# Patch embedding, latent attention, then attention through four routed heads per image

A Trainium2 kernel in raw Bass, and a series of changes to it. Each change is traced through the code, then its result is given.

The kernel embeds and normalises 17 tokens for each of 128 images, runs a 16-head attention over latent keys and values, and then sends each image through four of sixteen heads. The second attention runs in `NV` = 10 groups of `GU` = 14 tiles, each group in two halves of `GR` = 7 tiles. For each group TensorE gathers tokens, projects them, forms scores and applies weights; ScalarE and VectorE empty PSUM, split values into high and low fp16 parts and compute the softmax; GpSimd copies the high keys to the lower partitions with `keys_twice`, splits the softmax weights and spreads them into `bd`. Most group buffers have two slots chosen by `v % 2`. Counting semaphores alone order the engines, and most waits of this part name a count computed from the group and, where there is one, the half.

## The inputs

The reference program's inputs, by name, type and shape:

~~~text
x: float32 [128, 3, 64, 64]
cls_tok: float32 [1, 1, 256]
L0_tok_W: float32 [256, 768]
L0_tok_b: float32 [256]
L0_tok_pos_emb: float32 [16, 256]
L0_attn_wq: float32 [256, 256]
L0_attn_wk_a: float32 [64, 256]
L0_attn_wk_b: float32 [256, 64]
L0_attn_wv_a: float32 [64, 256]
L0_attn_wv_b: float32 [256, 64]
L0_attn_wo: float32 [256, 256]
L0_ffn_Wq: float32 [256, 1024]
L0_ffn_bq: float32 [1024]
L0_ffn_Wk: float32 [256, 1024]
L0_ffn_bk: float32 [1024]
L0_ffn_Wv: float32 [256, 1024]
L0_ffn_bv: float32 [1024]
L0_ffn_Wr: float32 [256, 16]
L0_ffn_br: float32 [16]
L0_ffn_Wo: float32 [256, 256]
L0_ffn_bo: float32 [256]
~~~

## The kernel

This version passes the check below. Parts that the changes do not touch are left out, as marked.

~~~python
from contextlib import ExitStack
import concourse.bass as bass
from concourse import mybir
ALU = mybir.AluOpType
ACT = mybir.ActivationFunctionType
AX_X = mybir.AxisListType.X
F32 = mybir.dt.float32
F16 = mybir.dt.float16
I32 = mybir.dt.int32
P = 128
B = 128
D = 256
KT = D // P
NPATCH = 16
NTOK = NPATCH + 1
PDIM = 768
PKT = PDIM // P
NH1, HD1 = 16, 16
NE, HD2 = 16, 64
NSLOT = 4
EPS = 1e-5
BANK = 512
QROW = 32
IPG = P // QROW
NGRP = B // IPG
CHUNKS = [[0]] + [[4 * c + 1 + i for i in range(4)] for c in range(NPATCH // 4)]
UG = 2
UI = UG * IPG
NU = NGRP // UG
HH = NH1 // 2
ROWH = HH * NTOK
TP = IPG
NTILE = (B * NSLOT + NE * (TP - 1)) // TP
GR = 7
GU = 2 * GR
PU = GU * TP
NV = NTILE // GU
NPAIR = NTILE * TP
assert NV * GU == NTILE
TCOL = TP * NTOK
SLOTS = 3 * GR
WHEAD = 2 * KT * 192
PITCH = QROW * HD2
XS, WS = 16.0, 64.0
ROUND = 2.0 ** 23
CONSTS = {}
_at = 0
CST_FIRST = 0
for _name, _n in (("ident", P), ("own_head", HH), ("even", 1), ("odd", 1), ("eps", 1), ("eps_scaled", 1), ("cos", D), ("sin", D),
# ... lines 50 to 53 left out
    if _name == "sin":
        CST_FIRST = _at
NCONST = _at
def free(ap, *dims):
    return bass.AP(ap.tensor, ap.offset, [tuple(ap.ap[0])] + [tuple(d) for d in dims])
def flat(ap):
    return ap.rearrange("p a b -> p (a b)")
def build(nc, a, out, pair_rows):
    with ExitStack() as ctx:
        padded_rows = nc.dram_tensor("padded_rows", (NPAIR * QROW, HD2), F32, kind="Internal").ap()
        wsplit = nc.dram_tensor("wsplit", (NE, P, WHEAD), F16, kind="Internal").ap()
        def sb(name, cols, dt=F32):
            return ctx.enter_context(nc.sbuf_tensor(name, [P, cols], dt))
        def sem(name):
            return ctx.enter_context(nc.semaphore(name))
# ... lines 69 to 76 left out
        bd = r1[:, _bd:_bd + 2 * GU * P].bitcast(F16).rearrange("p (u x g n) -> p u x g n", u=2, x=2, g=GU)
        _og = _bd + 2 * GU * P
        og = r1[:, _og:_og + NSLOT * NTOK * HD2].rearrange("p (s n) -> p s n", s=NSLOT)
        og2 = r1[:, 0:NTOK * D].rearrange("p (n d) -> p n d", n=NTOK)
        wst = r1[:, 0:4 * 1536].rearrange("p (s n) -> p s n", s=4)
        r2 = sb("r2", 6144)
        tokw = r2[:, 0:PKT * D].rearrange("p (k d) -> p k d", k=PKT)
        xn = r2[:, 1536:1536 + 8 * D].rearrange("p (r d) -> p r d", r=8)
        xnT = r2[:, 3584:3584 + 2 * KT * 512].rearrange("p (u k n) -> p u k n", u=2, k=KT)
        latk = r2[:, 5632:6144]
        v2 = r2[:, 0:1792].bitcast(F16).rearrange("p (u x g d) -> p u x g d", u=2, x=2, g=GU)
        o2 = r2[:, 1792:3584].rearrange("p (u g d) -> p u g d", u=2, g=GU)
        p2 = r2[:, 3584:4480].rearrange("p (u g q) -> p u g q", u=2, g=GU)
        p2T = r2[:, 4480:5376].rearrange("p (u g q) -> p u g q", u=2, g=GU)
        r3 = sb("r3", 2 * 2 * B * NTOK + B * QROW)
        qr = r3[:, 0:2 * B * NTOK].rearrange("p (f n) -> p f n", f=2)
        oT = qr
        kr = r3[:, 4352:8704].rearrange("p (f n) -> p f n", f=2)
        lat = r3[:, 8704:8704 + B * QROW]
        p1 = lat[:, 0:2048].rearrange("p (u b q) -> p u b q", u=2, b=32)
        p1T = lat[:, 2048:4096].rearrange("p (u b q) -> p u b q", u=2, b=32)
        _xg = 2 * KT * PU * QROW
        xg = r3[:, 0:_xg].bitcast(F16).rearrange("p (u k n) -> p u k n", u=2, k=2 * KT)
# ... lines 100 to 144 left out
        msumT = sb("msumT", KT * P)[:, :].rearrange("p (k n) -> p k n", k=KT)
        rt = r2[:, 2048:3584]
        warm = sb("warm", 1)
        idx = sb("idx", NSLOT, I32)
        heads = sb("heads", NTILE, I32)
        ps = ctx.enter_context(nc.psum_tensor("ps", [P, 8 * BANK], F32))
        def bank(i, lo=0, hi=BANK):
            return ps[:, i * BANK + lo:i * BANK + hi]
# ... lines 153 to 167 left out
        picked = sem("picked")
        bd_ready = sem("bd_ready")
        ps_clear = sem("ps_clear")
        lat_clear = sem("lat_clear")
# ... lines 172 to 182 left out
        rotated = sem("rotated")
        proj_in = sem("proj_in")
        proj_act = sem("proj_act")
        proj_dve = sem("proj_dve")
        lat_in = sem("lat_in")
        lat_ready = sem("lat_ready")
        latk_ready = sem("latk_ready")
        v_in = sem("v_in")
        v_act = sem("v_act")
# ... lines 192 to 240 left out
        k2_low = sem("k2_low")
        k2_twice = sem("k2_twice")
        v2_low = sem("v2_low")
        pT_high = sem("pT_high")
# ... lines 245 to 268 left out
        def turned_pairs(c):
            return sum(-(-len(x) // 2) for x in CHUNKS[:c + 1])
        NPROJ = 4 * len(CHUNKS)
        HALF_PROJ = NPROJ // 2
        def pair_rows_of(v, j):
            return bass.AP(padded_rows.tensor, (v * PU + j) * PITCH, [(HD2, QROW), (IPG * PITCH, GU), (1, HD2)])
        LATE = 5 * 16
        FIRST_PART = 3
        def slot_of(t):
            return t % SLOTS
# ... lines 279 to 291 left out
        BATCHES = [list(range(n, min(n + 4, NTOK))) for n in range(0, NTOK, 4)]
        WO_BANKS = 6
        OG_FIRST = 4
        NFILL = 8
        FILL_ACT = [0, 2, 4, 6, 7]
        FILL_DVE = [1, 3, 5]
# ... lines 298 to 301 left out
        def _(sp):
# ... lines 303 to 340 left out
            def heads_of(v):
                _, head = nc.values_load_multi_w_load_instructions(
                    heads[0:1, GU * v:GU * v + GU], engines=(mybir.EngineType.SP,), min_val=0, max_val=NE - 1,
                    skip_runtime_bounds_check_because="the head of a tile, and no more than NE - 1")
                return head
            def weights_in(head, at):
# ... lines 347 to 368 left out
            STORES = ((0, 4), (4, 8), (8, 12), (12, 15), (15, 17))
# ... lines 370 to 374 left out
        def _(pool):
            pool.memset(lat, 0.0).then_inc(lat_clear, 1)
            pool.memset(braw[:, :], 0.0).then_inc(b_clear, 1)
            pool.wait_ge(ld["tokb"], 16)
# ... lines 379 to 381 left out
            def rotate(w, i):
# ... lines 383 to 385 left out
                pool.tensor_tensor(w[:, 0, :], w[:, 0, :], w[:, 1, :], ALU.add).then_inc(rotated, 1)
            for n in CHUNKS[1]:
                bias(n)
            pool.wait_ge(ld["cst"], 16)
# ... lines 390 to 394 left out
            pool.wait_ge(ld["pos1"], 16)
            for c in CHUNKS[2:]:
                for n in c:
                    bias(n)
# ... lines 399 to 437 left out
            pool.wait_ge(ld["late"], LATE)
            def add_bias(n):
                pool.tensor_tensor(h[:, n, :], h[:, n, :], bo[:, :], ALU.add).then_inc(hbo_ready, 1)
            def biased(v):
                return min(NTOK, max(0, 2 * (v - 1)))
            def keys_twice(v, r):
                pool.wait_ge(k2_ready, 2 * v + r + 1)
                if v >= 2:
                    pool.wait_ge(s2_done, 2 * (v - 1))
                if v == 0 and r == 0:
                    pool.wait_ge(xg_clear, 4)
                    pool.wait_ge(bd_clear, 2)
                elif r == 0 and biased(v):
                    pool.wait_ge(hbo_ready, biased(v))
                elif r == 0 and v >= 2:
                    pool.wait_ge(bd_ready, 4 * (v - 1))
                else:
                    pool.wait_ge(k2_twice, 2 * v + r)
                lo, n = GR * TCOL * r, GR * TCOL
                pool.tensor_copy(k2[0:HD2, v % 2, lo:lo + n], k2[HD2:P, v % 2, lo:lo + n]).then_inc(k2_twice, 1)
            def split_weights(v):
                pool.wait_ge(p2T_ready, v + 1)
                used = lambda x: free(p2Tx[:, v % 2, x], (QROW, GU), (1, NTOK))
                full = free(p2T[:, v % 2], (QROW, GU), (1, NTOK))
                if v >= 2:
                    pool.wait_ge(bd_ready, 4 * (v - 1))
                pool.wait_ge(k2_twice, min(2 * v + 4, 2 * NV))
                pool.tensor_copy(used(0), full).then_inc(pT_high, 1)
                pool.wait_ge(pT_high, v + 1)
                pool.tensor_tensor(used(1), full, used(0), ALU.subtract).then_inc(pT_low, 1)
            def block_diagonal(v, r, x):
                if x:
                    pool.wait_ge(pT_low, v + 1)
                elif v >= 2:
                    pool.wait_ge(pv2_done, 2 * (v - 2) + r + 1)
                pool.tensor_tensor(free(bd[:, v % 2, x, GR * r, :], (P, GR), (QROW, IPG), (1, NTOK)),
                                   free(p2Tx[:, v % 2, x, GR * r], (QROW, GR), (0, IPG), (1, NTOK)),
                                   free(quad[:, :], (0, GR), (1, IPG), (0, NTOK)), ALU.mult).then_inc(bd_ready, 1)
            pool.wait_ge(made, 2)
            def block_diagonals(v, r):
                for x in range(2):
                    block_diagonal(v, r, x)
            for v in range(NV):
                keys_twice(v, 0)
                keys_twice(v, 1)
                if v >= 1:
                    split_weights(v - 1)
                    block_diagonals(v - 1, 0)
                    block_diagonals(v - 1, 1)
                for n in range(biased(v), biased(v + 1)):
                    add_bias(n)
            split_weights(NV - 1)
            block_diagonals(NV - 1, 0)
            block_diagonals(NV - 1, 1)
            for i in range(2):
                pool.wait_ge(o2_stored[i], len(range(i, NV, 2)) * IPG * 16)
            pool.wait_ge(idx_ready, 1)
            for s in range(NSLOT):
                pool.indirect_dma_start(og[:, s, :], None, padded_rows,
                                        bass.IndirectOffsetOnAxis(ap=idx[:, s:s + 1], axis=0))\
                    .then_inc(og_ready[s], 16)
        @block.scalar
        def _(act):
            def turned(c, k):
                i = (turned_pairs(c - 1) if c else 0) + k
                act.wait_ge(xn_turned, i + 1)
                if c >= 2:
                    act.wait_ge(proj_in, 4 * (c - 2) + 2)
                    act.wait_ge(lat_in, c - 1)
                n = min(2, len(CHUNKS[c]) - 2 * k) * P
                nc.scalar.activation(free(xnT[:, c % 2, 0, 2 * P * k:], (512, KT), (1, n)),
                                     free(bank(2 + k), (256, KT), (1, n)), ACT.Copy).then_inc(xnT_ready, 1)
            def project_out(r):
                act.wait_ge(proj_in, r + 1)
                chunk = CHUNKS[r // 4]
                nc.scalar.activation(free((qr if r % 4 < 2 else kr)[:, r % 2, chunk[0]:], (1, len(chunk)), (NTOK, B)),
                                     free(bank(4 + r % 4), (P, len(chunk)), (1, P)), ACT.Copy).then_inc(proj_act, 1)
            act.wait_ge(ld["cst"], 16)
            act.wait_ge(lat_clear, 1)
            def deviation(n):
                act.wait_ge(mv_ready, n + 1)
                nc.scalar.activation(sd[:, n:n + 1], mv[:, n, 1:2], ACT.Sqrt, bias=const("eps")).then_inc(sd_ready, 1)
            def latents_out(c):
                chunk = CHUNKS[c]
                act.wait_ge(lat_in, c + 1)
                for g in range(UG):
                    nc.scalar.activation(
                        free(lat[:, chunk[0] + P * g:], (1, len(chunk)), (QROW * UI, NU), (QROW, IPG)),
                        free(bank(2, g), (P, len(chunk)), (UI, NU), (UG, IPG)), ACT.Copy).then_inc(lat_ready, 1)
            def split_high(s):
                act.wait_ge(ld[f"w{s}"], 16)
# ... lines 529 to 531 left out
            deviation(0)
            for c in range(1, len(CHUNKS) + 1):
                positions = CHUNKS[c] if c < len(CHUNKS) else []
                for n in positions[:3]:
                    deviation(n)
                    if n == positions[0] and c >= 2:
                        project_out(4 * (c - 2) + 2)
                for k in range(-(-len(CHUNKS[c - 1]) // 2)):
                    turned(c - 1, k)
                for n in positions[3:]:
# ... lines 542 to 544 left out
                project_out(4 * (c - 1))
                latents_out(c - 1)
                if c == 2:
                    split_high(0)
# ... lines 549 to 554 left out
            nc.scalar.activation(wb[:, :], braw[:, :], ACT.Copy, scale=WS).then_inc(b_high, 1)
            project_out(4 * (len(CHUNKS) - 1) + 2)
            def v1_out(r):
                act.wait_ge(v_in, r + 1)
# ... lines 559 to 619 left out
            def fill_out(v, f):
                at = NFILL * v + f
                act.wait_ge(fill_done, at + 1)
                if v >= 2 and f == 0:
                    act.wait_ge(v2_in, 2 * (v - 1))
                    act.wait_ge(qk_done, 2 * (v - 1))
                first, n = fill_tokens(f)
                nc.scalar.activation(free(xg[:, v % 2, f // 2, first:], (QROW, PU), (1, n)),
                                     free(bank(fill_bank(at)), (1, PU), (PU, n)), ACT.Copy).then_inc(fill_act, 1)
            def q_out(v, r):
                act.wait_ge(qk_done, 2 * v + r + 1)
                if v < 2:
                    act.wait_ge(gap_clear, 1)
                else:
                    act.wait_ge(s2_done, 2 * (v - 1))
                    act.wait_ge(q2_low, 2 * (v - 1))
                nc.scalar.activation(free(q2[0:HD2, v % 2, GR * r, :], (P, GR), (QROW, IPG), (1, NTOK)),
                                     free(bank(2 + r)[0:HD2], (TCOL, GR), (NTOK, IPG), (1, NTOK)), ACT.Copy,
                                     scale=1 / (XS * WS)).then_inc(q2_ready, 1)
            def k_high(v, r):
                act.wait_ge(qk_done, 2 * v + r + 1)
                if v >= 2:
                    act.wait_ge(s2_done, 2 * (v - 1))
                    act.wait_ge(k2_twice, 2 * (v - 1))
                lo, n = GR * TCOL * r, GR * TCOL
                nc.scalar.activation(k2[HD2:P, v % 2, lo:lo + n], bank(2 + r, 0, n)[HD2:P], ACT.Copy,
                                     scale=1 / (XS * WS)).then_inc(k2_ready, 1)
            def v_out(v, r):
                act.wait_ge(v2_in, 2 * v + r + 1)
                if v >= 2:
                    act.wait_ge(pv2_done, 2 * (v - 1))
                    act.wait_ge(v2_low, 2 * (v - 1))
                nc.scalar.activation(free(v2[:, v % 2, 0, GR * r, :], (1, GR * HD2)), bank(4, 0, GR * HD2), ACT.Copy,
                                     scale=1 / (XS * WS)).then_inc(v2_ready, 1)
            def pick(v):
                act.wait_ge(s2_done, 2 * (v + 1))
                if v >= 2:
                    act.wait_ge(p2T_ready, v - 1)
                    act.wait_ge(rs2_ready, v - 1)
                for j in range(IPG):
                    rows = slice(QROW * j, QROW * j + QROW)
                    nc.scalar.activation(free(p2[rows, v % 2, 0, :], (GR * QROW, 2), (QROW, GR), (1, NTOK)),
                                         free(bank(5, NTOK * j)[rows], (BANK, 2), (TCOL, GR), (1, NTOK)),
                                         ACT.Copy).then_inc(picked, 1)
            def exponent(v):
                act.wait_ge(sub2_done, v + 1)
                nc.scalar.activation(p2[:, v % 2, :, 0:NTOK], p2[:, v % 2, :, 0:NTOK], ACT.Exp,
                                     scale=HD2 ** -0.5).then_inc(exp2_done, 1)
            for f in FILL_ACT:
                fill_out(0, f)
            for v in range(NV):
                def next_fill(f):
                    if v + 1 < NV:
                        fill_out(v + 1, f)
                q_out(v, 0)
                k_high(v, 0)
                next_fill(0)
                if v >= 1:
                    pick(v - 1)
                v_out(v, 0)
                next_fill(2)
                if v >= 1:
                    exponent(v - 1)
                q_out(v, 1)
                k_high(v, 1)
                next_fill(4)
                v_out(v, 1)
                next_fill(6)
                next_fill(7)
            pick(NV - 1)
            exponent(NV - 1)
            act.wait_ge(ld["late"], LATE)
            nc.scalar.activation(free(wo2x[:, 0, 0, :], (1, KT * D)), free(wo2[:, 0, :], (1, KT * D)), ACT.Copy,
# ... lines 693 to 697 left out
            for k in range(KT):
# ... lines 699 to 704 left out
                for i, batch in enumerate(BATCHES):
                    e = len(BATCHES) * k + i
                    act.wait_ge(og_turned, e + 1)
                    if k == 1 and i >= 2:
                        act.wait_ge(wo2_done, BATCHES[i - 2][-1] + 1)
                    n = P * len(batch)
# ... lines 711 to 713 left out
        def _(dve):
# ... lines 715 to 729 left out
                    c = (n - 8 + 3) // 4
                    dve.wait_ge(xn_turned, turned_pairs(c))
                dve.tensor_scalar(xn[:, n % 8, :], h[:, n, :], mv[:, n, 0:1], rstd[:, n:n + 1],
                                  ALU.subtract, ALU.mult).then_inc(xn_ready, 1)
            def project_out(r):
                dve.wait_ge(proj_in, r + 1)
                chunk = CHUNKS[r // 4]
                dve.tensor_copy(free((qr if r % 4 < 2 else kr)[:, r % 2, chunk[0]:], (1, len(chunk)), (NTOK, B)),
                                free(bank(4 + r % 4), (P, len(chunk)), (1, P))).then_inc(proj_dve, 1)
            def latents_out(c):
                dve.wait_ge(lat_ready, UG * (c + 1))
                if c >= 1:
                    dve.wait_ge(proj_in, 4 * c)
                chunk = CHUNKS[c]
                dve.tensor_copy(free(latk, (P, len(chunk)), (1, P)),
                                free(lat[:, chunk[0]:], (1, len(chunk)), (QROW, B))).then_inc(latk_ready, 1)
            def split_low(s):
                dve.wait_ge(w_high, s + 1)
                own = slice(NE // 2 * (s % 2), NE // 2 * (s % 2 + 1))
                dve.scalar_tensor_tensor(out=wring[:, own, s // 2, 1, :],
                                         in0=wst[:, s, :].rearrange("p (e d) -> p e d", e=NE // 2), scalar=WS,
                                         in1=wring[:, own, s // 2, 0, :], op0=ALU.mult, op1=ALU.subtract)\
                    .then_inc(w_low, 1)
            dve.wait_ge(ld["cls"], 16)
            norm_stats(0)
            norm_out(0)
            for c in range(1, len(CHUNKS) + 1):
                if c < len(CHUNKS):
                    for n in CHUNKS[c]:
                        norm_stats(n)
                        if n != CHUNKS[c][0]:
                            norm_out(n - 1)
                        elif c >= 2:
                            project_out(4 * (c - 2) + 3)
                    norm_out(CHUNKS[c][-1])
                else:
                    project_out(4 * (c - 2) + 3)
                project_out(4 * (c - 1) + 1)
                latents_out(c - 1)
                if c == 3:
                    split_low(0)
                if c == 4:
                    split_low(1)
                    split_low(2)
            project_out(4 * (len(CHUNKS) - 1) + 3)
            split_low(3)
            dve.wait_ge(b_high, 1)
            low_rows = slice(QROW, 2 * QROW)
            dve.scalar_tensor_tensor(out=wb[low_rows, :], in0=braw[low_rows, :], scalar=WS, in1=wb[low_rows, :],
                                     op0=ALU.mult, op1=ALU.subtract).then_inc(b_split, 1)
            def v_out(r):
                dve.wait_ge(v_in, r + 1)
                dve.tensor_copy(free(v1[:, 2 * r, :], (1, BANK)), bank(4 + r % 4)).then_inc(v_dve, 1)
# ... lines 783 to 785 left out
            def scores(u):
                return free(bank(2 * (u % 2)), (BANK, 2), (NTOK, 16), (1, NTOK))
            def soft_in(u):
                dve.wait_ge(s_done, u + 1)
                dve.tensor_reduce(mx[:, u % 2, :], scores(u), AX_X, ALU.max).then_inc(mx_ready, 1)
                dve.wait_ge(mx_ready, u + 1)
                if u >= 2:
                    dve.wait_ge(p1T_ready, u - 1)
                dve.tensor_tensor(free(p1[:, u % 2], (512, 2), (32, 16), (1, NTOK)), scores(u),
                                  free(mx[:, u % 2, :], (16, 2), (1, 16), (0, NTOK)),
                                  ALU.subtract).then_inc(sub_done, 1)
            dve.wait_ge(v_in, NGRP // 4)
            for i in range(NU + 3):
# ... lines 799 to 805 left out
                if i < NU:
                    soft_in(i)
                if i == 0:
                    v_out(9)
# ... lines 810 to 928 left out
            def one_hot(lo, hi):
                for s in range(NSLOT):
                    if s == 0:
                        step(dve.tensor_scalar(hot[:, lo:hi], const("pair")[:, lo:hi], at_slot[:, 0:1], None,
                                               ALU.is_equal))
                    else:
                        last = s == NSLOT - 1
                        ins = dve.scalar_tensor_tensor(
                            out=pairs_of[:, lo:hi] if last else hot[:, lo:hi], in0=const("pair")[:, lo:hi],
                            scalar=at_slot[:, s:s + 1], in1=hot[:, lo:hi], op0=ALU.is_equal, op1=ALU.add)
                        if last:
                            ins.then_inc(pairs_ready, 1)
                        else:
                            step(ins)
            one_hot(0, 2 * PU)
            def fill_out(v, f):
                at = NFILL * v + f
                dve.wait_ge(fill_done, at + 1)
                if v >= 2 and f == 1:
                    dve.wait_ge(v2_in, 2 * (v - 1))
                    dve.wait_ge(qk_done, 2 * (v - 1))
                first, n = fill_tokens(f)
                dve.tensor_copy(free(xg[:, v % 2, f // 2, first:], (QROW, PU), (1, n)),
                                free(bank(fill_bank(at)), (1, PU), (PU, n))).then_inc(fill_dve, 1)
            def low_halves(v, r):
                dve.wait_ge(q2_ready, 2 * v + r + 1)
                if v >= 2:
                    dve.wait_ge(s2_done, 2 * (v - 1))
                else:
                    dve.wait_ge(gap_clear, 2)
                lo, n = GR * TCOL * r, GR * TCOL
                rows = ((P, GR), (QROW, IPG), (1, NTOK))
                dve.scalar_tensor_tensor(
                    out=free(q2[HD2:P, v % 2, GR * r, :], *rows),
                    in0=free(bank(2 + r)[0:HD2], (TCOL, GR), (NTOK, IPG), (1, NTOK)), scalar=1 / (XS * WS),
                    in1=free(q2[0:HD2, v % 2, GR * r, :], *rows), op0=ALU.mult, op1=ALU.subtract).then_inc(q2_low, 1)
                dve.wait_ge(k2_ready, 2 * v + r + 1)
                dve.scalar_tensor_tensor(
                    out=k2l[0:HD2, v % 2, lo:lo + n], in0=bank(2 + r, 0, n)[HD2:P], scalar=1 / (XS * WS),
                    in1=k2[HD2:P, v % 2, lo:lo + n], op0=ALU.mult, op1=ALU.subtract).then_inc(k2_low, 1)
            def v_low(v, r):
                dve.wait_ge(v2_ready, 2 * v + r + 1)
                if v >= 2:
                    dve.wait_ge(pv2_done, 2 * (v - 1))
                dve.scalar_tensor_tensor(
                    out=free(v2[:, v % 2, 1, GR * r, :], (1, GR * HD2)), in0=bank(4, 0, GR * HD2),
                    scalar=1 / (XS * WS), in1=free(v2[:, v % 2, 0, GR * r, :], (1, GR * HD2)),
                    op0=ALU.mult, op1=ALU.subtract).then_inc(v2_low, 1)
            def soft_in(v):
                dve.wait_ge(picked, IPG * (v + 1))
                dve.tensor_reduce(mx[:, v % 2, 0:GU], p2[:, v % 2, :, 0:NTOK], AX_X, ALU.max).then_inc(mx2_ready, 1)
                dve.wait_ge(mx2_ready, v + 1)
                dve.tensor_tensor(p2[:, v % 2, :, 0:NTOK], p2[:, v % 2, :, 0:NTOK],
                                  free(mx[:, v % 2, :], (1, GU), (0, NTOK)), ALU.subtract).then_inc(sub2_done, 1)
            def soft_out(v):
                dve.wait_ge(exp2_done, v + 1)
                if v < 2:
                    dve.wait_ge(gap_clear, 3)
                if v >= 2:
                    dve.wait_ge(pT_low, v - 1)
                dve.transpose(free(p2T[:, v % 2], (1, GU * QROW)), free(p2[:, v % 2], (1, GU * QROW)))\
                    .then_inc(p2T_ready, 1)
                dve.tensor_reduce(rs[:, v % 2, 0:GU], p2[:, v % 2, :, 0:NTOK], AX_X, ALU.add).then_inc(rs2_ready, 1)
                dve.wait_ge(rs2_ready, v + 1)
                if v >= 2:
                    dve.wait_ge(o2_ready, 2 * (v - 1))
                dve.reciprocal(rinv[:, v % 2, 0:GU], rs[:, v % 2, 0:GU]).then_inc(rinv2_ready, 1)
            def head_out(v, r):
                dve.wait_ge(pv2_done, 2 * v + r + 1)
                dve.wait_ge(rinv2_ready, v + 1)
                if v >= 2:
                    dve.wait_ge(o2_stored[v % 2], v // 2 * IPG * 16)
                dve.tensor_tensor(o2[:, v % 2, GR * r:GR * r + GR, :], free(bank(7), (HD2, GR), (1, HD2)),
                                  free(rinv[:, v % 2, GR * r:], (1, GR), (0, HD2)), ALU.mult).then_inc(o2_ready, 1)
            for f in FILL_DVE:
                fill_out(0, f)
            for v in range(NV):
                def next_fill(f):
                    if v + 1 < NV:
                        fill_out(v + 1, f)
                if v >= 2:
                    head_out(v - 2, 0)
                low_halves(v, 0)
                next_fill(1)
                if v == 0:
                    one_hot(2 * PU, NPAIR)
                if v >= 2:
                    head_out(v - 2, 1)
                v_low(v, 0)
                if v >= 1:
                    soft_in(v - 1)
                next_fill(3)
                if v >= 1:
                    soft_out(v - 1)
                low_halves(v, 1)
                next_fill(5)
                v_low(v, 1)
            head_out(NV - 2, 0)
            soft_in(NV - 1)
            head_out(NV - 2, 1)
            soft_out(NV - 1)
            head_out(NV - 1, 0)
            head_out(NV - 1, 1)
            dve.wait_ge(wo2_high, 1)
            dve.scalar_tensor_tensor(out=free(wo2x[:, 1, 0, :], (1, KT * D)), in0=free(wo2[:, 0, :], (1, KT * D)),
                                     scalar=WS, in1=free(wo2x[:, 0, 0, :], (1, KT * D)), op0=ALU.mult,
                                     op1=ALU.subtract).then_inc(wo2_split, 1)
            def lay_out(s):
                dve.wait_ge(og_ready[s], 16)
# ... lines 1038 to 1062 left out
        def _(pe):
# ... lines 1064 to 1072 left out
            def turn(c, k):
                pe.wait_ge(xn_ready, CHUNKS[c][min(2 * k + 1, len(CHUNKS[c]) - 1)] + 1)
                if c >= 1 and k == 0:
                    pe.wait_ge(lat_ready, UG * c)
                if c >= 2 and k == 1:
                    pe.wait_ge(xnT_ready, turned_pairs(c - 1))
                for i, n in enumerate(CHUNKS[c][2 * k:2 * k + 2]):
                    for t in range(KT):
                        mm = pe.transpose(bank(2 + k, 256 * t + P * i, 256 * t + P * i + P),
                                          xn[:, n % 8, P * t:P * t + P], ident)
                mm.then_inc(xn_turned, 1)
            def project(r, moving, weights, kts):
                if r >= 4:
                    pe.wait_ge(proj_dve if r % 2 else proj_act, (r - 4) // 2 + 1)
                n = P * len(CHUNKS[r // 4])
                for k in range(kts):
                    mm = pe.matmul(bank(4 + r % 4, 0, n), weights(k)[:, P * (r % 2):P * (r % 2) + P], moving(k),
                                   start=k == 0, stop=k == kts - 1)
                mm.then_inc(proj_in, 1)
            def q_and_latents(c):
                n = P * len(CHUNKS[c])
                pe.wait_ge(xnT_ready, turned_pairs(c))
                if c == 0:
                    pe.wait_ge(rotated, 2)
                tokens = lambda k: xnT[:, c % 2, k, 0:n]
                project(4 * c, tokens, lambda k: wq[:, k, 0, :], KT)
                project(4 * c + 1, tokens, lambda k: wq[:, k, 0, :], KT)
                if c == 0:
                    pe.wait_ge(ld["wlat"], 16)
                for k in range(KT):
                    mm = pe.matmul(bank(2, 0, n), wlat[:, k, :], tokens(k), start=k == 0, stop=k == KT - 1)
                mm.then_inc(lat_in, 1)
            def keys(c):
                if c == 0:
                    pe.wait_ge(rotated, 3)
                pe.wait_ge(latk_ready, c + 1)
                latents = lambda k: latk[:, 0:P * len(CHUNKS[c])]
                project(4 * c + 2, latents, lambda k: wk[:, 0, :], 1)
                project(4 * c + 3, latents, lambda k: wk[:, 0, :], 1)
            def keep_awake(times):
                for i in range(times):
                    pe.matmul(bank(3), ident16[:, :], free(ident16[:, :], (0, 4), (1, P)), start=True, stop=True)
            pe.wait_ge(ps_clear, 1)
            pe.wait_ge(ld["tokw"], 16)
            for c in range(1, len(CHUNKS) + 1):
                positions = CHUNKS[c] if c < len(CHUNKS) else []
                for n in positions[:3]:
                    embed(n)
                    if n == positions[0] and c >= 2:
                        keys(c - 2)
                if c == 1:
                    pe.wait_ge(ld["cst"], 16)
                for k in range(-(-len(CHUNKS[c - 1]) // 2)):
                    turn(c - 1, k)
                for n in positions[3:]:
# ... lines 1128 to 1130 left out
                q_and_latents(c - 1)
            keys(len(CHUNKS) - 1)
            def scores(u):
                pe.wait_ge(kx0_ready, u + 1)
                pe.wait_ge(kx1_ready, HH * (u + 1))
                if u >= 2:
                    pe.wait_ge(sub_done, u - 1)
                for f in range(2):
                    for i in range(UI):
                        j, at = QROW * (i % IPG), i // IPG * ROWH
                        img = UI * u + UG * (i % IPG) + i // IPG
                        mm = pe.matmul(bank(2 * (u % 2) + f, at, at + ROWH)[j:j + NTOK],
                                       qr[:, f, NTOK * img:NTOK * img + NTOK],
                                       kx[:, u % 2, f, ROWH * i:ROWH * i + ROWH], start=True, stop=True)
                mm.then_inc(s_done, 1)
            def weigh(u):
# ... lines 1147 to 1149 left out
                for turn, j in enumerate((0, 2, 1, 3)):
                    rows = slice(QROW * j, QROW * j + NTOK)
                    if turn >= 2:
                        pe.wait_ge(pv_done, IPG * u + turn - 1)
                    for g in range(UG):
                        for f in range(2):
                            at = 2 * P * (j % 2) + P * g + 2 * NTOK * f
                            for c in range(4):
                                b = 16 * f + HH * g + 2 * c
                                lo = P * f + QROW * c
                                mm = pe.matmul(bank(4 + 2 * (u % 2) + j // 2, at, at + 2 * NTOK)[QROW * c:QROW * c + QROW],
                                               v1[rows, UG * u + g, lo:lo + QROW],
                                               p1T[rows, u % 2, b:b + 2, 0:NTOK], start=True, stop=True)
                    mm.then_inc(pv_done, 1)
            pe.wait_ge(ld["late"], LATE)
            pe.wait_ge(lat_ready, UG * len(CHUNKS))
            for r in range(NGRP // 2):
                if r == 8:
                    scores(0)
                if r == 12:
                    scores(1)
                if r < 4:
                    pe.wait_ge(proj_dve if r % 2 else proj_act, HALF_PROJ - 1 + r // 2)
                else:
                    pe.wait_ge(v_dve if r % 2 else v_act, (r - 4) // 2 + 1)
                for i in range(2):
                    g = 2 * r + i
                    mm = pe.matmul(bank(4 + r % 4, D * i, D * i + D), lat[:, P * g:P * g + P], wv[:, :],
                                   start=True, stop=True)
                mm.then_inc(v_in, 1)
# ... lines 1180 to 1188 left out
            def sum_tokens(n):
                pe.wait_ge(xl_ready, n + 1)
                for k in range(KT):
                    for x in (xh, xl):
                        mm = pe.matmul(bank(4 + k, 0, P), x[:, n, P * k:P * k + P], ident16[:, :],
                                       start=n == 0 and x is xh, stop=n == NTOK - 1 and x is xl)
                return mm
            SUM_LAG = 5
# ... lines 1197 to 1221 left out
            def gather(v, f):
                at = NFILL * v + f
                if v == 2 and f == 0:
                    pe.wait_ge(pairs_ready, 2)
                before = [i for i in range(at) if fill_bank(i) == fill_bank(at)]
                if before:
                    w, prev = divmod(before[-1], NFILL)
                    if prev in FILL_ACT:
                        pe.wait_ge(fill_act, len(FILL_ACT) * w + FILL_ACT.index(prev) + 1)
                    else:
                        pe.wait_ge(fill_dve, len(FILL_DVE) * w + FILL_DVE.index(prev) + 1)
                first, tokens = fill_tokens(f)
                for i in range(tokens):
                    n, k = first + i, f // 2
                    x = (xh, xl)[k // KT]
                    lo = P * (k % KT)
                    mm = pe.matmul(bank(fill_bank(at), PU * i, PU * i + PU), x[:, n, lo:lo + P],
                                   pairs_of[:, PU * v:PU * v + PU], start=True, stop=True)
                mm.then_inc(fill_done, 1)
            def gathered(v):
                pe.wait_ge(fill_act, len(FILL_ACT) * (v + 1))
                pe.wait_ge(fill_dve, len(FILL_DVE) * (v + 1))
            TERMS = [(k, w, x) for k in range(KT) for w, x in ((0, 0), (1, 0), (0, 1))]
            def qk(v, r):
                at = 2 * v + r
                if at >= 2:
                    pe.wait_ge(q2_low, at - 1)
                    pe.wait_ge(k2_low, at - 1)
                for i in range(GR):
                    t = GR * at + i
                    if i in (0, FIRST_PART):
                        pe.wait_ge(head_in[part_of(t)], landed(t))
                    dst = bank(2 + r, TCOL * i, TCOL * i + TCOL)
                    pe.matmul(dst, wb[:, 0:P], free(tile_head[:, t:t + 1], (0, TCOL)), start=True, stop=False)
                    for m, (k, w, x) in enumerate(TERMS):
                        mm = pe.matmul(dst, wring[:, slot_of(t), k, w, 0:P],
                                       free(xg[:, v % 2, KT * x + k, P * (t % GU):], (QROW, TP), (1, NTOK)),
                                       start=False, stop=m == len(TERMS) - 1)
                mm.then_inc(qk_done, 1)
            def v_of(v, r):
                at = 2 * v + r
                if v < 2:
                    pe.wait_ge(xg_clear, 2 * (v + 1))
                if at >= 1:
                    pe.wait_ge(v2_low, at)
                for i in range(GR):
                    t = GR * at + i
                    g = t % GU
                    dst = bank(4, HD2 * i, HD2 * i + HD2)
                    pe.matmul(dst, free(tile_head[:, t:t + 1], (0, P)), wb[:, P:], start=True, stop=False)
                    for m, (k, w, x) in enumerate(TERMS):
                        mm = pe.matmul(dst, xg[:, v % 2, KT * x + k, P * g:P * g + P],
                                       wring[:, slot_of(t), k, w, P:], start=False, stop=m == len(TERMS) - 1)
                mm.then_inc(v2_in, 1)
            def scores2(v, r):
                pe.wait_ge(q2_low, 2 * v + r + 1)
                pe.wait_ge(k2_low, 2 * v + r + 1)
                pe.wait_ge(k2_twice, 2 * v + r + 1)
                if v == 0:
                    pe.wait_ge(gap_clear, 2)
                if v >= 1:
                    pe.wait_ge(picked, IPG * v)
                for i in range(GR):
                    g = GR * r + i
                    dst = bank(5 + r, TCOL * i, TCOL * i + TCOL)
                    pe.matmul(dst, q2[:, v % 2, g, :], k2[:, v % 2, TCOL * g:TCOL * g + TCOL], start=True, stop=False)
                    mm = pe.matmul(dst, q2[:, v % 2, g, :], k2l[:, v % 2, TCOL * g:TCOL * g + TCOL],
                                   start=False, stop=True)
                mm.then_inc(s2_done, 1)
            def weigh2(v, r):
                pe.wait_ge(bd_ready, 4 * v + 2 * r + 2)
                if v < 2:
                    pe.wait_ge(bd_clear, 2)
                pe.wait_ge(v2_low, 2 * v + r + 1)
                if 2 * v + r >= 1:
                    pe.wait_ge(o2_ready, 2 * v + r)
                for i in range(GR):
                    g = GR * r + i
                    for m, (b, x) in enumerate(((0, 0), (0, 1), (1, 0))):
                        mm = pe.matmul(bank(7, HD2 * i, HD2 * i + HD2), bd[:, v % 2, b, g, :], v2[:, v % 2, x, g, :],
                                       start=m == 0, stop=m == 2)
                mm.then_inc(pv2_done, 1)
# ... lines 1304 to 1306 left out
            for f in range(NFILL):
                gather(0, f)
            for v in range(NV):
                def next_fills(*fs):
                    for f in fs:
                        if v + 1 < NV:
                            gather(v + 1, f)
                gathered(v)
                qk(v, 0)
                if v >= 2:
                    weigh2(v - 2, 0)
                next_fills(0, 1)
                if v >= 1:
                    scores2(v - 1, 1)
                if v >= 2:
                    weigh2(v - 2, 1)
                v_of(v, 0)
                next_fills(2, 3)
                qk(v, 1)
                next_fills(4)
                scores2(v, 0)
                next_fills(5)
                v_of(v, 1)
                next_fills(6, 7)
            scores2(NV - 1, 1)
            weigh2(NV - 2, 0)
            weigh2(NV - 2, 1)
            weigh2(NV - 1, 0)
            weigh2(NV - 1, 1)
            pe.wait_ge(ld["late"], LATE)
            def turn_heads(k, i):
                e = len(BATCHES) * k + i
                pe.wait_ge(og2_dve, 2 * (k + 1) - (i == 0))
                pe.wait_ge(og2_act, 2 * (k + 1) - (i == 0))
                if k == 1:
                    pe.wait_ge(ogT_ready, i + 1 if i < 2 else e - 1)
# ... lines 1343 to 1390 left out
def kernel(**inputs):
# ... lines 1392 to 1396 left out
    def tiled(w):
        return np.ascontiguousarray(w.reshape(-1, P, w.shape[1]).transpose(1, 0, 2))
# ... lines 1399 to 1428 left out
    aps = {n: nc.dram_tensor(f"in_{n}", v.shape, mb.dt.from_np(v.dtype), kind="ExternalInput").ap()
           for n, v in arrays.items()}
    out = nc.dram_tensor("out", (B, NTOK, D), F32, kind="ExternalOutput").ap()
    pair_rows = nc.dram_tensor("pair_rows", (NPAIR, NTOK * HD2), F32, kind="Internal").ap()
# ... lines 1433 to 1436 left out
~~~

## The check

Each version is built for the chip and then run in the instruction-level simulator with its race detector on. The run must end, and the outputs must be finite and agree with the reference within bounds. A version can fail by a data race (a PSUM bank conflict among them), a semaphore race, a deadlock, NaN or inf, wrong values, a read of memory that it has not written, or a refusal by the build. The simulator fills memory that was never written with NaN and refuses most reads of bytes that still belong to an earlier tile.

## Change 1, to the kernel above

~~~diff
--- before.py
+++ after.py
@@ -450,6 +450,8 @@
                 elif r == 0 and biased(v):
                     pool.wait_ge(hbo_ready, biased(v))
                 elif r == 0 and v >= 2:
+                    pool.wait_ge(bd_ready, 4 * (v - 2) + 2)
+                elif r == 1 and v >= 2:
                     pool.wait_ge(bd_ready, 4 * (v - 1))
                 else:
                     pool.wait_ge(k2_twice, 2 * v + r)
@@ -475,17 +477,21 @@
                                    free(quad[:, :], (0, GR), (1, IPG), (0, NTOK)), ALU.mult).then_inc(bd_ready, 1)
             pool.wait_ge(made, 2)
             def block_diagonals(v, r):
+                if r == 1:
+                    pool.wait_ge(k2_twice, min(2 * v + 5, 2 * NV))
                 for x in range(2):
                     block_diagonal(v, r, x)
             for v in range(NV):
                 keys_twice(v, 0)
+                if v >= 2:
+                    block_diagonals(v - 2, 1)
                 keys_twice(v, 1)
                 if v >= 1:
                     split_weights(v - 1)
                     block_diagonals(v - 1, 0)
-                    block_diagonals(v - 1, 1)
                 for n in range(biased(v), biased(v + 1)):
                     add_bias(n)
+            block_diagonals(NV - 2, 1)
             split_weights(NV - 1)
             block_diagonals(NV - 1, 0)
             block_diagonals(NV - 1, 1)
@@ -671,15 +677,15 @@
                 def next_fill(f):
                     if v + 1 < NV:
                         fill_out(v + 1, f)
+                if v >= 1:
+                    pick(v - 1)
                 q_out(v, 0)
                 k_high(v, 0)
                 next_fill(0)
                 if v >= 1:
-                    pick(v - 1)
+                    exponent(v - 1)
                 v_out(v, 0)
                 next_fill(2)
-                if v >= 1:
-                    exponent(v - 1)
                 q_out(v, 1)
                 k_high(v, 1)
                 next_fill(4)
@@ -1006,8 +1012,6 @@
                 def next_fill(f):
                     if v + 1 < NV:
                         fill_out(v + 1, f)
-                if v >= 2:
-                    head_out(v - 2, 0)
                 low_halves(v, 0)
                 next_fill(1)
                 if v == 0:
@@ -1018,12 +1022,13 @@
                 if v >= 1:
                     soft_in(v - 1)
                 next_fill(3)
+                low_halves(v, 1)
+                next_fill(5)
                 if v >= 1:
                     soft_out(v - 1)
-                low_halves(v, 1)
-                next_fill(5)
                 v_low(v, 1)
-            head_out(NV - 2, 0)
+                if v >= 1:
+                    head_out(v - 1, 0)
             soft_in(NV - 1)
             head_out(NV - 2, 1)
             soft_out(NV - 1)
@@ -1313,8 +1318,6 @@
                             gather(v + 1, f)
                 gathered(v)
                 qk(v, 0)
-                if v >= 2:
-                    weigh2(v - 2, 0)
                 next_fills(0, 1)
                 if v >= 1:
                     scores2(v - 1, 1)
@@ -1328,8 +1331,9 @@
                 next_fills(5)
                 v_of(v, 1)
                 next_fills(6, 7)
+                if v >= 1:
+                    weigh2(v - 1, 0)
             scores2(NV - 1, 1)
-            weigh2(NV - 2, 0)
             weigh2(NV - 2, 1)
             weigh2(NV - 1, 0)
             weigh2(NV - 1, 1)
~~~

The change moves `pick` and `exponent` earlier on ScalarE, `soft_out` later on VectorE, the second `block_diagonals` half one iteration later on GpSimd, and `weigh2(v - 1, 0)` with its `head_out` to the iteration's end. Two things are to be checked: whether `exponent(v - 1)` can get its `sub2_done` count before `v_out(v, 0)` runs, and whether each `bd_ready` threshold still names the block its waiter needs.

In iteration 1 ScalarE's order is `pick(0)`, `q_out(1, 0)`, `k_high(1, 0)`, `next_fill(0)`, `exponent(0)`, `v_out(1, 0)`. `exponent(0)` starts with `act.wait_ge(sub2_done, v + 1)`, a wait for 1, and the first increment comes from `soft_in(0)` on VectorE. There `soft_in(v - 1)` still stands behind `v_low(v, 0)`, and `v_low(1, 0)` waits for `v2_ready` at 2 + 0 + 1 = 3. Iteration 0 supplies two. The third is `v_out(1, 0)`, queued behind `exponent(0)`.

The Trainium skill's page "PSUM — Partial Sum Buffer" states that both engines' queues are strict FIFO. ScalarE therefore holds with `sub2_done` at 0 and VectorE with `v2_ready` at 2, each in front of the increment that the other needs. The circle is closed.

`bd_ready` rises by four per group, still in group and half order. `keys_twice(2, 1)` waits for 4, which `block_diagonals(0, 1)` completes, and `weigh2` waits for `4 * v + 2 * r + 2`, its own block. Those thresholds hold; the softmax order alone stops the kernel.

Verdict: it deadlocks.

Result: the version deadlocked.

~~~text
DeadlockException: Deadlock detected!
simulate(): machine quiescent with 30 timeline(s) still parked — deadlock:
  core 0 I-1318: parked on SemWait { wait: SyncWait { sync_type: semaphore, id: 208, ant_name: Some("k2_ready"), wait_mode: sem_ge_imm, wait_value: Some(4), wait_reg: None }, receive_overhead_ns: 8 }
  core 0 I-2085: parked on SemWait { wait: SyncWait { sync_type: semaphore, id: 218, ant_name: Some("sub2_done"), wait_mode: sem_ge_imm, wait_value: Some(1), wait_reg: None }, receive_overhead_ns: 8 }
  core 0 I-2087: parked on DeviceAcquire { device: Engine { engine: Activation, component: WAIT_STAGE }, role: OTHER, parts: DeviceParts { mask: 65535, mode: 0 } }
  core 0 I-2089: parked on DeviceAcquire { device: Engine { engine: Activation, component: WAIT_STAGE }, role: OTHER, parts: DeviceParts { mask: 65535, mode: 0 } }
[cut]
~~~

## Change 2, to the kernel above

~~~diff
--- before.py
+++ after.py
@@ -461,7 +461,7 @@
                 full = free(p2T[:, v % 2], (QROW, GU), (1, NTOK))
                 if v >= 2:
                     pool.wait_ge(bd_ready, 4 * (v - 1))
-                pool.wait_ge(k2_twice, min(2 * v + 4, 2 * NV))
+                pool.wait_ge(k2_twice, min(2 * v + 3, 2 * NV))
                 pool.tensor_copy(used(0), full).then_inc(pT_high, 1)
                 pool.wait_ge(pT_high, v + 1)
                 pool.tensor_tensor(used(1), full, used(0), ALU.subtract).then_inc(pT_low, 1)
@@ -474,21 +474,20 @@
                                    free(p2Tx[:, v % 2, x, GR * r], (QROW, GR), (0, IPG), (1, NTOK)),
                                    free(quad[:, :], (0, GR), (1, IPG), (0, NTOK)), ALU.mult).then_inc(bd_ready, 1)
             pool.wait_ge(made, 2)
-            def block_diagonals(v, r):
-                for x in range(2):
-                    block_diagonal(v, r, x)
-            for v in range(NV):
-                keys_twice(v, 0)
-                keys_twice(v, 1)
+            for v in range(NV + 1):
+                if v < NV:
+                    keys_twice(v, 0)
                 if v >= 1:
                     split_weights(v - 1)
-                    block_diagonals(v - 1, 0)
-                    block_diagonals(v - 1, 1)
-                for n in range(biased(v), biased(v + 1)):
-                    add_bias(n)
-            split_weights(NV - 1)
-            block_diagonals(NV - 1, 0)
-            block_diagonals(NV - 1, 1)
+                    for r in range(2):
+                        for x in range(2):
+                            block_diagonal(v - 1, r, x)
+                if v < NV:
+                    keys_twice(v, 1)
+                    if v >= 1:
+                        pool.wait_ge(k2_twice, 2 * v + 2)
+                    for n in range(biased(v), biased(v + 1)):
+                        add_bias(n)
             for i in range(2):
                 pool.wait_ge(o2_stored[i], len(range(i, NV, 2)) * IPG * 16)
             pool.wait_ge(idx_ready, 1)
@@ -671,15 +670,15 @@
                 def next_fill(f):
                     if v + 1 < NV:
                         fill_out(v + 1, f)
+                if v >= 1:
+                    pick(v - 1)
                 q_out(v, 0)
                 k_high(v, 0)
                 next_fill(0)
                 if v >= 1:
-                    pick(v - 1)
+                    exponent(v - 1)
                 v_out(v, 0)
                 next_fill(2)
-                if v >= 1:
-                    exponent(v - 1)
                 q_out(v, 1)
                 k_high(v, 1)
                 next_fill(4)
@@ -765,7 +764,6 @@
                 else:
                     project_out(4 * (c - 2) + 3)
                 project_out(4 * (c - 1) + 1)
-                latents_out(c - 1)
                 if c == 3:
                     split_low(0)
                 if c == 4:
@@ -1006,26 +1004,23 @@
                 def next_fill(f):
                     if v + 1 < NV:
                         fill_out(v + 1, f)
-                if v >= 2:
-                    head_out(v - 2, 0)
+                if v >= 1:
+                    soft_in(v - 1)
                 low_halves(v, 0)
                 next_fill(1)
                 if v == 0:
                     one_hot(2 * PU, NPAIR)
-                if v >= 2:
-                    head_out(v - 2, 1)
-                v_low(v, 0)
-                if v >= 1:
-                    soft_in(v - 1)
-                next_fill(3)
                 if v >= 1:
                     soft_out(v - 1)
+                v_low(v, 0)
+                next_fill(3)
                 low_halves(v, 1)
                 next_fill(5)
                 v_low(v, 1)
-            head_out(NV - 2, 0)
+                if v >= 1:
+                    head_out(v - 1, 0)
+                    head_out(v - 1, 1)
             soft_in(NV - 1)
-            head_out(NV - 2, 1)
             soft_out(NV - 1)
             head_out(NV - 1, 0)
             head_out(NV - 1, 1)
@@ -1105,8 +1100,8 @@
             def keys(c):
                 if c == 0:
                     pe.wait_ge(rotated, 3)
-                pe.wait_ge(latk_ready, c + 1)
-                latents = lambda k: latk[:, 0:P * len(CHUNKS[c])]
+                pe.wait_ge(lat_ready, UG * (c + 1))
+                latents = lambda k: free(lat[:, CHUNKS[c][0]:], (1, len(CHUNKS[c])), (QROW, B))
                 project(4 * c + 2, latents, lambda k: wk[:, 0, :], 1)
                 project(4 * c + 3, latents, lambda k: wk[:, 0, :], 1)
             def keep_awake(times):
@@ -1162,7 +1157,6 @@
                                                p1T[rows, u % 2, b:b + 2, 0:NTOK], start=True, stop=True)
                     mm.then_inc(pv_done, 1)
             pe.wait_ge(ld["late"], LATE)
-            pe.wait_ge(lat_ready, UG * len(CHUNKS))
             for r in range(NGRP // 2):
                 if r == 8:
                     scores(0)
~~~

The change feeds `keys` from `lat` without the `latk` copy, places GpSimd's weight splitting between the two `keys_twice` calls, and reorders softmax and `head_out` calls on ScalarE and VectorE. Two things are to be checked: whether `keys` reads from `lat` finished values in the order `latk` held, and whether `keys_twice(v, 1)` is sufficiently ordered behind the `block_diagonal` calls now preceding it.

`lat_ready` rises by `UG` = 2 per chunk, and `keys(c)` now waits for `UG * (c + 1)`, the count the `latk` copy waited for. The pattern `(1, len(CHUNKS[c])), (QROW, B)` walks position, then image, the order in which `latk` was filled. `keys(4)` waits for 10, which also covers the wait removed before the value projection. This place holds.

In GpSimd's iteration 1, `split_weights(0)` and four `block_diagonal` calls now precede `keys_twice(1, 1)`. That copy takes the final `else` and waits for `k2_twice` at 3, already given by `keys_twice(1, 0)`. Its other wait, `k2_ready` at 4, comes from `k_high(1, 1)`, which needs no block. The copy does not wait for `bd_ready`.

The Trainium skill's page "GPSIMD Engine Reference" states that consecutive instructions are no barrier between the eight cores. In `block_diagonal(0, 1, 1)` core 4 reads `p2Tx` on partitions 64-79. The copy reads `k2[HD2:P, ...]` into partitions 0-63, so core 0 reads partitions 64-79 too. Two unordered cores both reading the same partitions are unsafe on trn2, although the bytes differ. This is a race.

Verdict: it fails with a data race.

Result: the version failed with a data race.

~~~text
RaceCondition: Serialization hazard (Pool instruction with Q7 core 4 reading SBUF partitions 64-79 then Pool instruction with Q7 core 0 reading SBUF partitions 64-79): the earlier instruction is Pool instruction #99 and engine Pool is only synchronized with Pool instructions through #95 when the current instruction issues; two Q7 cores both reading, or both writing, the same 16 SBUF partitions at the same time can corrupt data and hang the Pool engine (seen on trn2 hardware). Make the Pool engine wait for the earlier instruction's completion before it issues the current one.
Earlier instruction:
[cut]
~~~

## Change 3, to the kernel above

This one passes the check and is taken as given; later changes start from it.

~~~diff
--- before.py
+++ after.py
@@ -450,6 +450,8 @@
                 elif r == 0 and biased(v):
                     pool.wait_ge(hbo_ready, biased(v))
                 elif r == 0 and v >= 2:
+                    pool.wait_ge(bd_ready, 4 * (v - 2) + 2)
+                elif r == 1 and v >= 2:
                     pool.wait_ge(bd_ready, 4 * (v - 1))
                 else:
                     pool.wait_ge(k2_twice, 2 * v + r)
@@ -475,17 +477,21 @@
                                    free(quad[:, :], (0, GR), (1, IPG), (0, NTOK)), ALU.mult).then_inc(bd_ready, 1)
             pool.wait_ge(made, 2)
             def block_diagonals(v, r):
+                if r == 1:
+                    pool.wait_ge(k2_twice, min(2 * v + 5, 2 * NV))
                 for x in range(2):
                     block_diagonal(v, r, x)
             for v in range(NV):
                 keys_twice(v, 0)
+                if v >= 2:
+                    block_diagonals(v - 2, 1)
                 keys_twice(v, 1)
                 if v >= 1:
                     split_weights(v - 1)
                     block_diagonals(v - 1, 0)
-                    block_diagonals(v - 1, 1)
                 for n in range(biased(v), biased(v + 1)):
                     add_bias(n)
+            block_diagonals(NV - 2, 1)
             split_weights(NV - 1)
             block_diagonals(NV - 1, 0)
             block_diagonals(NV - 1, 1)
@@ -1006,8 +1012,6 @@
                 def next_fill(f):
                     if v + 1 < NV:
                         fill_out(v + 1, f)
-                if v >= 2:
-                    head_out(v - 2, 0)
                 low_halves(v, 0)
                 next_fill(1)
                 if v == 0:
@@ -1018,12 +1022,13 @@
                 if v >= 1:
                     soft_in(v - 1)
                 next_fill(3)
+                low_halves(v, 1)
+                next_fill(5)
                 if v >= 1:
                     soft_out(v - 1)
-                low_halves(v, 1)
-                next_fill(5)
                 v_low(v, 1)
-            head_out(NV - 2, 0)
+                if v >= 1:
+                    head_out(v - 1, 0)
             soft_in(NV - 1)
             head_out(NV - 2, 1)
             soft_out(NV - 1)
@@ -1313,8 +1318,6 @@
                             gather(v + 1, f)
                 gathered(v)
                 qk(v, 0)
-                if v >= 2:
-                    weigh2(v - 2, 0)
                 next_fills(0, 1)
                 if v >= 1:
                     scores2(v - 1, 1)
@@ -1328,8 +1331,9 @@
                 next_fills(5)
                 v_of(v, 1)
                 next_fills(6, 7)
+                if v >= 1:
+                    weigh2(v - 1, 0)
             scores2(NV - 1, 1)
-            weigh2(NV - 2, 0)
             weigh2(NV - 2, 1)
             weigh2(NV - 1, 0)
             weigh2(NV - 1, 1)
~~~

## Change 4, on top of change 3

~~~diff
--- before.py
+++ after.py
@@ -444,15 +444,13 @@
                 pool.wait_ge(k2_ready, 2 * v + r + 1)
                 if v >= 2:
                     pool.wait_ge(s2_done, 2 * (v - 1))
-                if v == 0 and r == 0:
+                if r == 0 and v == 0:
                     pool.wait_ge(xg_clear, 4)
                     pool.wait_ge(bd_clear, 2)
+                elif r == 1 and v >= 1:
+                    pool.wait_ge(bd_ready, 4 * v)
                 elif r == 0 and biased(v):
                     pool.wait_ge(hbo_ready, biased(v))
-                elif r == 0 and v >= 2:
-                    pool.wait_ge(bd_ready, 4 * (v - 2) + 2)
-                elif r == 1 and v >= 2:
-                    pool.wait_ge(bd_ready, 4 * (v - 1))
                 else:
                     pool.wait_ge(k2_twice, 2 * v + r)
                 lo, n = GR * TCOL * r, GR * TCOL
@@ -463,7 +461,7 @@
                 full = free(p2T[:, v % 2], (QROW, GU), (1, NTOK))
                 if v >= 2:
                     pool.wait_ge(bd_ready, 4 * (v - 1))
-                pool.wait_ge(k2_twice, min(2 * v + 4, 2 * NV))
+                pool.wait_ge(k2_twice, min(2 * v + 3, 2 * NV))
                 pool.tensor_copy(used(0), full).then_inc(pT_high, 1)
                 pool.wait_ge(pT_high, v + 1)
                 pool.tensor_tensor(used(1), full, used(0), ALU.subtract).then_inc(pT_low, 1)
@@ -476,25 +474,20 @@
                                    free(p2Tx[:, v % 2, x, GR * r], (QROW, GR), (0, IPG), (1, NTOK)),
                                    free(quad[:, :], (0, GR), (1, IPG), (0, NTOK)), ALU.mult).then_inc(bd_ready, 1)
             pool.wait_ge(made, 2)
-            def block_diagonals(v, r):
-                if r == 1:
-                    pool.wait_ge(k2_twice, min(2 * v + 5, 2 * NV))
-                for x in range(2):
-                    block_diagonal(v, r, x)
-            for v in range(NV):
-                keys_twice(v, 0)
-                if v >= 2:
-                    block_diagonals(v - 2, 1)
-                keys_twice(v, 1)
+            for v in range(NV + 1):
+                if v < NV:
+                    keys_twice(v, 0)
                 if v >= 1:
                     split_weights(v - 1)
-                    block_diagonals(v - 1, 0)
-                for n in range(biased(v), biased(v + 1)):
-                    add_bias(n)
-            block_diagonals(NV - 2, 1)
-            split_weights(NV - 1)
-            block_diagonals(NV - 1, 0)
-            block_diagonals(NV - 1, 1)
+                    for r in range(2):
+                        for x in range(2):
+                            block_diagonal(v - 1, r, x)
+                if v < NV:
+                    keys_twice(v, 1)
+                    if v >= 1:
+                        pool.wait_ge(k2_twice, 2 * v + 2)
+                    for n in range(biased(v), biased(v + 1)):
+                        add_bias(n)
             for i in range(2):
                 pool.wait_ge(o2_stored[i], len(range(i, NV, 2)) * IPG * 16)
             pool.wait_ge(idx_ready, 1)
@@ -677,15 +670,15 @@
                 def next_fill(f):
                     if v + 1 < NV:
                         fill_out(v + 1, f)
+                if v >= 1:
+                    pick(v - 1)
                 q_out(v, 0)
                 k_high(v, 0)
                 next_fill(0)
                 if v >= 1:
-                    pick(v - 1)
+                    exponent(v - 1)
                 v_out(v, 0)
                 next_fill(2)
-                if v >= 1:
-                    exponent(v - 1)
                 q_out(v, 1)
                 k_high(v, 1)
                 next_fill(4)
@@ -1012,25 +1005,23 @@
                 def next_fill(f):
                     if v + 1 < NV:
                         fill_out(v + 1, f)
+                if v >= 1:
+                    soft_in(v - 1)
                 low_halves(v, 0)
                 next_fill(1)
                 if v == 0:
                     one_hot(2 * PU, NPAIR)
-                if v >= 2:
-                    head_out(v - 2, 1)
+                if v >= 1:
+                    soft_out(v - 1)
                 v_low(v, 0)
-                if v >= 1:
-                    soft_in(v - 1)
                 next_fill(3)
                 low_halves(v, 1)
                 next_fill(5)
-                if v >= 1:
-                    soft_out(v - 1)
                 v_low(v, 1)
                 if v >= 1:
                     head_out(v - 1, 0)
+                    head_out(v - 1, 1)
             soft_in(NV - 1)
-            head_out(NV - 2, 1)
             soft_out(NV - 1)
             head_out(NV - 1, 0)
             head_out(NV - 1, 1)
@@ -1167,7 +1158,6 @@
                                                p1T[rows, u % 2, b:b + 2, 0:NTOK], start=True, stop=True)
                     mm.then_inc(pv_done, 1)
             pe.wait_ge(ld["late"], LATE)
-            pe.wait_ge(lat_ready, UG * len(CHUNKS))
             for r in range(NGRP // 2):
                 if r == 8:
                     scores(0)
@@ -1319,10 +1309,6 @@
                 gathered(v)
                 qk(v, 0)
                 next_fills(0, 1)
-                if v >= 1:
-                    scores2(v - 1, 1)
-                if v >= 2:
-                    weigh2(v - 2, 1)
                 v_of(v, 0)
                 next_fills(2, 3)
                 qk(v, 1)
@@ -1333,8 +1319,9 @@
                 next_fills(6, 7)
                 if v >= 1:
                     weigh2(v - 1, 0)
-            scores2(NV - 1, 1)
-            weigh2(NV - 2, 1)
+                scores2(v, 1)
+                if v >= 1:
+                    weigh2(v - 1, 1)
             weigh2(NV - 1, 0)
             weigh2(NV - 1, 1)
             pe.wait_ge(ld["late"], LATE)
~~~

The change ends TensorE's iteration with `scores2(v, 1)` and `weigh2(v - 1, 1)`, moves softmax steps earlier, splits weights between the `keys_twice` calls, and drops a `lat_ready` wait. Two things are to be checked: whether `scores2(v, 1)` can get `k2_twice` while `keys_twice(v, 1)` waits for `bd_ready`, and whether the value projection's reads of `lat` stay ordered after `latents_out` by the remaining waits.

`scores2(v, 1)` waits for `k2_twice` at 2v + 2, and `keys_twice(v, 1)` waits for `bd_ready` at 4v, the four blocks of group v - 1. Those need `soft_out(v - 1)`, then `exponent(v - 1)`, `soft_in(v - 1)` and `pick(v - 1)`, which waits for `s2_done` at 2v. `scores2(v - 1, 1)` gave that count in the previous TensorE iteration. `exponent(v - 1)` stands before `v_out(v, 0)`, but `soft_in(v - 1)` now opens VectorE's iteration ahead of `v_low(v, 0)`, so neither engine holds the other. `weigh2(v - 1, 0)`, queued before `scores2(v, 1)`, needs `o2_ready` at 2(v - 1), given by `head_out(v - 2, 1)` in the iteration before. `weigh2(v - 1, 1)` needs `head_out(v - 1, 0)`, which that `weigh2(v - 1, 0)` releases. The chain ends. On GpSimd, from v = 1 on, the copy in `keys_twice(v, 1)` thus starts behind all four blocks, `split_weights(v - 1)` starts behind the copy before it through `k2_twice` at 2v + 1, and the new wait at 2v + 2 holds `add_bias` behind `keys_twice(v, 1)`.

The removed wait asked for `lat_ready` at 2 × 5 = 10. `keys(4)` still stands before the value projection on TensorE and waits for `latk_ready` at 5. VectorE's fifth `latents_out` waits for `lat_ready` at 10 before the copy that makes this increment. All of `lat` is therefore written before the value projection's matmuls are reached.

Verdict: it passes the check.

Result: the version passed the check.
